# A change to a kernel

A Trainium2 kernel in Tile for eight cores. Each change is traced through the code before it is run; then its result is given, and at the end why.

## The inputs

From the reference program:

~~~python
kernel_name = 'mk_xattn_ffn_d1_seqx_r8_a43367'
~~~

The reference program's inputs, by name, type and shape, before any split over the cores:

~~~text
x: bfloat16 [64, 128, 128]
ctx_1024: bfloat16 [64, 77, 128]
L0_xattn_q_w: bfloat16 [128, 128]
L0_xattn_k_w: bfloat16 [128, 128]
L0_xattn_norm_w: bfloat16 [128]
L0_xattn_gate_w: bfloat16 [128, 128]
L0_xattn_gate_b: bfloat16 [128]
L0_ffn_gate_W: bfloat16 [128, 8]
L0_ffn_gate_b: bfloat16 [8]
L0_ffn_W1: bfloat16 [8, 128, 256]
L0_ffn_b1: bfloat16 [8, 256]
L0_ffn_W2: bfloat16 [8, 256, 128]
L0_ffn_b2: bfloat16 [8, 128]
L0_ffn_ln_gamma: bfloat16 [128]
L0_ffn_ln_beta: bfloat16 [128]
~~~

## The kernel

This version passes the check below.

~~~python
import math
import concourse.bass as bass
from concourse import mybir
BF = mybir.dt.bfloat16
F32 = mybir.dt.float32
U16 = mybir.dt.uint16
OP = mybir.AluOpType
AF = mybir.ActivationFunctionType
AX = mybir.AxisListType
NT = 8
S = 128
D = 128
K = 77
E = 8
GROUPS = ((0, 1, 2, 3), (4, 5, 6, 7))
CHUNKS = ((0, 1), (2, 3), (4, 5), (6,), (7,))
BANKS = 7
TICK, TICK0, ENTRY, FILL = 3.413, 1.64, 3080.0, 3500.0
CAPS = {"acc": 2, "h": 4, "a": 5}
LAT = {"V": 0.13, "A": 0.17, "PE": 0.2, "P": 0.1, "D": 1.35, "N": 0.0}
RANK = []
PICK = {}
def input_shard_spec():
    eight = ("core_a", "core_b", "hbm")
    return {"x": (eight, None, None), "ctx_1024": (eight, None, None)}
class PT:
    def __init__(self, shape, dtype, ring, name):
        self.shape, self.dtype, self.ring, self.name = shape, dtype, ring, name
        self.tile, self.bank = None, None
    def __getitem__(self, idx):
        return PV(self, idx)
class PV:
    def __init__(self, pt, idx):
        self.pt, self.idx = pt, idx
        n = 1
        idx = idx if isinstance(idx, tuple) else (idx,)
        idx = idx + (slice(None),) * (len(pt.shape) - len(idx))
        for i, (s, x) in enumerate(zip(pt.shape, idx)):
            if i and isinstance(x, slice):
                n *= len(range(*x.indices(s)))
        self.n = n
        self.dtype = pt.dtype
def width(v):
    if isinstance(v, PV):
        return v.n
    n = 1
    for s in v.shape[1:]:
        n *= s
    return n
def region(v):
    if isinstance(v, PV):
        return (v.pt, 0, 1, 0, 1)
    pitch = v.ap[0][0]
    off = v.offset
    p0 = off // pitch if pitch else 0
    f0 = off - p0 * pitch
    f1 = f0 + 1 + sum(s * (n - 1) for s, n in v.ap[1:])
    return (v.tensor.name, p0, p0 + max(1, v.ap[0][1]), f0, f1)
def is_view(v):
    return isinstance(v, PV) or (hasattr(v, "ap") and hasattr(v, "tensor"))
def cost(eng, m, out, ins, kw):
    n = width(out)
    w = max([n] + [width(i) for i in ins])
    ptr = sum(is_view(kw.get(k)) for k in ("scalar", "scalar1", "scalar2", "bias", "scale"))
    sb = not any(isinstance(i, PV) for i in ins + [out])
    bf = all(i.dtype == BF for i in ins + [out])
    if eng == "PE":
        return 0.000515 * columns(out, ins)
    if eng == "N":
        return 0.0
    if eng == "A":
        return 0.05 + 0.000835 * n + 0.093 * ptr + 0.044 * sb
    if eng == "P":
        if OP.pow in (kw.get("op"), kw.get("op1")):
            return 0.35 + 0.16 * n
        return (0.5 if ptr else 0.1 if bf else 0.18) + (0.00193 if bf else 0.00173) * n
    if m in ("bn_stats", "tensor_reduce"):
        return 0.065 + 0.00104 * w
    if m in ("max", "max_index", "bn_aggr", "reciprocal"):
        return 0.08
    if m == "tensor_scalar" and sb and bf:
        return 0.065 + 0.065 * ptr + 0.00027 * n
    if m == "tensor_tensor" and sb and bf:
        return 0.065 + 0.00053 * n
    if m == "tensor_scalar" and sb:
        return 0.065 + 0.065 * ptr + 0.0005 * n
    return 0.065 + 0.065 * ptr + 0.00104 * n
def columns(out, ins):
    n = width(out) * (2 if any(i.dtype == F32 for i in ins) else 1)
    return n if n > 64 else 190
class Clock:
    def __init__(self):
        self.count, self.hot = {}, {}
    def tick(self, t):
        return int((t - TICK0) // TICK)
    def streak(self, k):
        if k not in self.hot:
            self.hot[k] = self.streak(k - 1) + 1 if k > -3 and self.count.get(k - 1, 0.0) >= ENTRY else 0
        return self.hot[k]
    def rate(self, t):
        n = self.streak(self.tick(t))
        return 1 / 1200 if n == 0 else 1 / 2400 if n == 1 else 1 / 1950
    def run(self, t, cols, share):
        start = t
        while cols > 1e-6:
            k = self.tick(t)
            end = TICK0 + (k + 1) * TICK
            r = self.rate(t)
            n = min(cols, max((end - t) / r, 1e-3))
            self.count[k] = self.count.get(k, 0.0) + n * share
            t += n * r
            cols -= n
        return t - start
class Op:
    def __init__(self, **kw):
        self.__dict__.update(kw)
class Sched:
    def __init__(self):
        self.ops, self.hist, self.loaded = [], {}, {}
    def add(self, alts, reads, writes, tail=0.0, cols=0, share=1.0, extra=0.0, link=None):
        o = Op(alts=alts, preds={}, succs=[], idx=len(self.ops), pts=[], ready=0.0, tail=tail, cols=cols,
               share=share, extra=extra, link=link)
        for v, wr in [(r, False) for r in reads] + [(w, True) for w in writes]:
            key, p0, p1, f0, f1 = region(v)
            if isinstance(key, PT):
                if key not in o.pts:
                    o.pts.append(key)
            else:
                o.ready = max(o.ready, self.loaded.get(key, 0.0))
            h = self.hist.setdefault(key, [])
            for q, qw, a0, a1, b0, b1 in h:
                if (wr or qw) and a0 < p1 and p0 < a1 and b0 < f1 and f0 < b1 and q is not o:
                    o.preds[q.idx] = q
            if wr:
                h[:] = [x for x in h if not (p0 <= x[2] and x[3] <= p1 and f0 <= x[4] and x[5] <= f1) or x[0] is o]
            h.append((o, wr, p0, p1, f0, f1))
        for q in o.preds.values():
            q.succs.append(o)
        o.key = str(region(writes[0])[0]) if not isinstance(writes[0], PV) else writes[0].pt.name
        self.ops.append(o)
        return o
    def paths(self):
        for o in reversed(self.ops):
            e = o.alts[0][0]
            o.path = o.extra + min(a[1] for a in o.alts) + max(
                (s.path + (0.0 if e == s.alts[0][0] == "PE" else LAT[e]) for s in o.succs), default=o.tail)
    def plan(self, prio):
        clock = Clock()
        npred = [len(o.preds) for o in self.ops]
        choice = [None] * len(self.ops)
        end, eng = [0.0] * len(self.ops), [None] * len(self.ops)
        left, bank = {}, {}
        for o in self.ops:
            for pt in o.pts:
                left[pt] = left.get(pt, 0) + 1
        free = {e: 0.0 for e in LAT}
        bank_pt, bank_free = [None] * BANKS, [0.0] * BANKS
        live = {r: 0 for r in CAPS}
        cand, order, last = {}, [], 0.0
        def enter(o):
            out = []
            pick = choice[o.link.idx] if o.link else PICK.get(o.idx)
            for n, a in enumerate(o.alts):
                if pick not in (None, n):
                    continue
                t = o.ready
                for q in o.preds.values():
                    t = max(t, end[q.idx] + (0.0 if eng[q.idx] == a[0] == "PE" else LAT[eng[q.idx]]))
                out.append((t + o.extra, a, n))
            cand[o.idx] = (o, out)
        for o in self.ops:
            if not npred[o.idx]:
                enter(o)
        while cand:
            fr = min(((bank_free[k], k) for k in range(BANKS) if bank_pt[k] is None), default=None)
            opts = []
            for o, out in cand.values():
                tb = 0.0
                new = [pt for pt in o.pts if pt not in bank]
                if new:
                    if fr is None or live[new[0].ring] >= CAPS[new[0].ring]:
                        continue
                    tb = fr[0]
                if len(out) > 1:
                    t, a, n = min(((max(t, tb, free[a[0]]), a, n) for t, a, n in out),
                                  key=lambda x: x[0] + x[1][1] + (0.15 if x[1][0] == "V" else 0.0))
                else:
                    t, a, n = out[0]
                    t = max(t, tb, free[a[0]])
                opts.append((t, -prio[o.idx], o.idx, a, o, n))
            assert opts, "no operation can be placed"
            first = min(opts, key=lambda x: x[:3])
            t, _, _, a, o, n = min((x for x in opts if x[3][0] == first[3][0] and x[0] <= first[0] + 0.1),
                                key=lambda x: (x[1], x[0], x[2]))
            del cand[o.idx]
            choice[o.idx] = n
            if a[0] == "PE":
                f = max(free["PE"], 0.55)
                while f + 128 * clock.rate(f) <= t and clock.count.get(clock.tick(f), 0.0) < FILL:
                    f += clock.run(f, 128, 1.0)
                    order.append((None, None))
                dur = clock.run(t, o.cols, o.share)
                if t > f + 0.01:
                    dur += 200 * clock.rate(t)
            else:
                dur = a[1]
            eng[o.idx], end[o.idx] = a[0], t + dur
            o.t0, o.end = t, t + dur
            free[a[0]] = t + dur
            last = max(last, t + dur + o.tail)
            for pt in o.pts:
                if pt not in bank:
                    bank[pt] = fr[1]
                    bank_pt[fr[1]] = pt
                    live[pt.ring] += 1
                left[pt] -= 1
                k = bank[pt]
                bank_free[k] = max(bank_free[k], t + dur + LAT[a[0]])
                if not left[pt]:
                    bank_pt[k] = None
                    live[pt.ring] -= 1
            for s in o.succs:
                npred[s.idx] -= 1
                if not npred[s.idx]:
                    enter(s)
            order.append((o, a))
        return last, order, bank
    def run(self, filler):
        self.paths()
        last, order, bank = self.plan(RANK or [o.path for o in self.ops])
        for pt, k in bank.items():
            pt.bank = k
        for o, a in order:
            if o is None:
                filler()
            else:
                a[2]()
        return last
def kernel(tc, ins, outs):
    nc = tc.nc
    out = outs[0]
    sc = Sched()
    null = ("N", "copy", (), {})
    real = {"V": nc.vector, "A": nc.scalar, "PE": nc.tensor, "P": nc.gpsimd}
    def resolve(v):
        if isinstance(v, PV):
            pt = v.pt
            if pt.tile is None:
                pt.tile = psum.tile(list(pt.shape), pt.dtype, name=pt.name, tag=f"bank{pt.bank}")
            return pt.tile[v.idx]
        return v
    def alt(*choices, link=None):
        alts, reads, writes = [], [], []
        for eng, m, args, kw in choices:
            if eng == "N":
                alts.append(("N", 0.0, lambda: None))
                continue
            o = kw["out"] if "out" in kw else args[0]
            rd = [v for k, v in list(enumerate(args[1:])) + list(kw.items()) if k != "out" and is_view(v)]
            core = [v for k, v in list(enumerate(args[1:])) + list(kw.items())
                    if k not in ("out", "scalar", "scalar1", "scalar2", "bias", "scale") and is_view(v)]
            if m == "matmul" and not kw.get("start"):
                rd = rd + [o]
            def emit(eng=eng, m=m, args=args, kw=kw):
                i = getattr(real[eng], m)(*[resolve(v) for v in args], **{k: resolve(v) for k, v in kw.items()})
                tc.keep_in_program_order(i)
            alts.append((eng, cost(eng, m, o, core, kw), emit))
            reads += rd
            writes.append(o)
        if choices[0][0] == "PE":
            lhs = kw["lhsT"] if "lhsT" in kw else args[1]
            return sc.add(alts, reads, writes, cols=columns(o, core), share=lhs.shape[0] / 128)
        return sc.add(alts, reads, writes, link=link)
    def TT(**kw):
        return alt(("P", "tensor_tensor", (), kw), ("V", "tensor_tensor", (), kw))
    def TS(**kw):
        return alt(("V", "tensor_scalar", (), kw), ("P", "tensor_scalar", (), kw))
    def CP(**kw):
        return alt(("A", "copy", (), kw), ("V", "tensor_copy", (), kw))
    def STT(**kw):
        return ("V", "scalar_tensor_tensor", (), kw)
    def scaled(mid, src, scale, other, op, dst):
        h = alt(("A", "activation", (), dict(out=mid, in_=src, func=AF.Copy, scale=scale)), null)
        alt(("P", "tensor_tensor", (), dict(out=dst, in0=mid, in1=other, op=op)),
            STT(out=dst, in0=src, scalar=scale, in1=other, op0=OP.mult, op1=op), link=h)
    class Rec:
        def __init__(self, eng):
            self.eng = eng
        def __getattr__(self, m):
            return lambda *args, **kw: alt((self.eng, m, args, kw))
    V, A, PE, P = (Rec(e) for e in ("V", "A", "PE", "P"))
    with (
        tc.sbuf_pool(name="const", bufs=1) as cp,
        tc.psum_pool(name="psum", bufs=1) as psum,
    ):
        nc.scalar.preload_act_table_set("exp_and_others")
        x_p = [cp.tile([S, 2, D], BF, name=f"x_{p}") for p in range(4)]
        ctx_p = [cp.tile([K, 2, D + 1], BF, name=f"ctx_{p}") for p in range(4)]
        xr = ins["x"].rearrange("b s d -> s b d")
        cr = ins["ctx_1024"].rearrange("b s d -> s b d")
        qw = cp.tile([D, D], BF, name="qw")
        kw = cp.tile([D, D], BF, name="kw")
        gw = cp.tile([D, D], BF, name="gw")
        w_b = cp.tile([S, D], BF, name="w_b")
        gb_r = cp.tile([1, 2, D], BF, name="gb_r")
        gWb = cp.tile([D, E], BF, name="gWb")
        fgb_r = cp.tile([1, E], BF, name="fgb_r")
        b1c = cp.tile([128, E, 2], BF, name="b1c")
        b2r = cp.tile([E, D], BF, name="b2r")
        gam_b = cp.tile([S, D], BF, name="gam_b")
        bet_b = cp.tile([S, D], BF, name="bet_b")
        w1 = cp.tile([D, E, 256], BF, name="w1")
        w2 = cp.tile([128, E, 2, D], BF, name="w2")
        for p in range(4):
            nc.gpsimd.memset(ctx_p[p][:, :, D : D + 1], 1.0)
        def ld(q, tile, dst, src, t):
            q.dma_start(out=dst, in_=src)
            sc.loaded[tile[:].tensor.name] = t
        sy, ac = nc.sync, nc.scalar
        row = lambda n: ins[n].rearrange("(o p) -> o p", o=1)
        def ld_x(q, p, t):
            ld(q, x_p[p], x_p[p][:], xr[:, 2 * p : 2 * p + 2, :], t)
        def ld_c(q, p, t):
            ld(q, ctx_p[p], ctx_p[p][:, :, 0:D], cr[:, 2 * p : 2 * p + 2, :], t)
        ld_x(sy, 0, 2.52)
        ld_x(ac, 1, 3.02)
        ld(sy, w_b, w_b[:], ins["L0_xattn_norm_w"][:].partition_broadcast(S), 3.2)
        ld(ac, qw, qw[:], ins["L0_xattn_q_w"][:, :], 3.56)
        ld(sy, kw, kw[:], ins["L0_xattn_k_w"][:, :], 3.78)
        ld_c(ac, 0, 4.32)
        ld_c(sy, 1, 4.54)
        ld(ac, gw, gw[:], ins["L0_xattn_gate_w"][:, :], 5.76)
        ld_x(sy, 2, 5.06)
        ld_x(ac, 3, 6.66)
        for j in range(2):
            ld(sy, gb_r, gb_r[:, j, :], row("L0_xattn_gate_b"), 5.8)
        ld_c(sy, 2, 6.88)
        ld_c(sy, 3, 7.16)
        ld(sy, gWb, gWb[:], ins["L0_ffn_gate_W"][:, :], 7.38)
        ld(sy, fgb_r, fgb_r[:], row("L0_ffn_gate_b"), 7.7)
        ld(sy, w1, w1[:], ins["L0_ffn_W1"].rearrange("e d h -> d e h"), 9.63)
        ld(sy, b1c, b1c[:], ins["L0_ffn_b1"].rearrange("e (p c) -> p e c", c=2), 10.08)
        ld(sy, w2, w2[:], ins["L0_ffn_W2"].rearrange("e (p c) d -> p e c d", c=2), 11.64)
        ld(sy, b2r, b2r[:], ins["L0_ffn_b2"][:, :], 11.65)
        ld(sy, bet_b, bet_b[:], ins["L0_ffn_ln_beta"][:].partition_broadcast(S), 11.83)
        ld(sy, gam_b, gam_b[:], ins["L0_ffn_ln_gamma"][:].partition_broadcast(S), 12.01)
        ident = cp.tile([128, 128], BF, name="ident")
        ident32 = cp.tile([128, 128], F32, name="ident32")
        ones = cp.tile([128, 128], BF, name="ones")
        cmask = cp.tile([128, 128], BF, name="cmask")
        mhalf = cp.tile([128, 8], F32, name="mhalf")
        ohid = cp.tile([64, 1], F32, name="ohid")
        offd = cp.tile([128, E, E], BF, name="offd")
        rl_m = cp.tile([128, E, 2, 64], BF, name="rl_m")
        sel = cp.tile([E, 64], BF, name="sel")
        n_p = [cp.tile([S, 2, D + 1], BF, name=f"n_{p}") for p in range(4)]
        nc.vector.memset(ones[:], 1.0)
        nc.vector.memset(mhalf[:], -0.5)
        nc.vector.memset(cmask[:], 0.0)
        nc.vector.memset(rl_m[:], 0.0)
        nc.vector.memset(sel[:], 0.0)
        nc.vector.memset(offd[:], -1.0)
        for p in range(4):
            nc.gpsimd.memset(n_p[p][:, :, D : D + 1], 1.0)
        nc.gpsimd.affine_select(
            out=ident[:], in_=ones[:], compare_op=OP.is_equal, fill=0.0, base=0,
            pattern=[[-1, 128]], channel_multiplier=1,
        )
        nc.gpsimd.affine_select(
            out=cmask[:], in_=cmask[:], compare_op=OP.is_ge, fill=-1e30, base=0,
            pattern=[[-1, 128]], channel_multiplier=1,
        )
        nc.gpsimd.tensor_copy(out=ident32[:], in_=ident[:])
        for q in (0, 32):
            nc.gpsimd.iota(ohid[q : q + 32, :], pattern=[[0, 1]], base=0, channel_multiplier=1,
                           allow_small_or_imprecise_dtypes=True)
        nc.gpsimd.affine_select(out=offd[:], in_=offd[:], compare_op=OP.not_equal, fill=0.0, base=0,
                                pattern=[[1, E], [-1, E]], channel_multiplier=0)
        count = [0]
        def ps(shape, dt, ring="a"):
            count[0] += 1
            return PT(shape, dt, ring, f"ps{count[0]}")
        def T(shape, dt, name):
            return cp.tile(shape, dt, name=name)
        a_ps = ps([D, D], F32)
        PE.matmul(a_ps[:], lhsT=qw[:], rhs=kw[:], start=True, stop=True)
        a_s = T([D, D], BF, "a_s")
        alt(("A", "mul", (), dict(out=a_s[:], in_=a_ps[:], mul=1.0 / math.sqrt(D))),
            ("V", "tensor_scalar", (), dict(out=a_s[:], in0=a_ps[:], scalar1=1.0 / math.sqrt(D), scalar2=None,
                                            op0=OP.mult)))
        gT_ps = ps([D, D], BF)
        PE.transpose(gT_ps[:], gw[:], ident[:])
        gwT = T([D, D], BF, "gwT")
        CP(out=gwT[:], in_=gT_ps[:])
        x1_p = [T([S, 2, D], F32, f"x1_{p}") for p in range(4)]
        xb_p = [T([S, 2, D], F32, f"xb_{p}") for p in range(4)]
        xn_p = [T([S, 2, D], F32, f"xn_{p}") for p in range(4)]
        mine_p = [T([S, 2, D], BF, f"mine_{p}") for p in range(4)]
        hc_p = [T([S, 2, D], F32, f"hc_{p}") for p in range(4)]
        def stats(src, name):
            mv = T([S, 2, 2], F32, name)
            st = T([S, 2, 6], F32, name + "st")
            for i in range(2):
                V.bn_stats(out=st[:, i, :], in_=src[:, i, :])
            for i in range(2):
                V.bn_aggr(out=mv[:, i, :], in_=st[:, i, :])
            return mv
        def attn_pair(p):
            R = range(2)
            x, ctx_a, n_aug, x1, xn = x_p[p], ctx_p[p], n_p[p], x1_p[p], xn_p[p]
            def U(shape, dt, name):
                return T(shape, dt, f"{name}{p}")
            mv = stats(x, f"mva{p}")
            vv = U([S, 2, 2], F32, "vv")
            TS(out=vv[:, :, 0], in0=mv[:, :, 1], scalar1=1e-5, scalar2=None, op0=OP.add)
            TS(out=vv[:, :, 1], in0=mv[:, :, 1], scalar1=1.0 + 1e-6, scalar2=1e-11,
                            op0=OP.mult, op1=OP.add)
            ra = U([S, 2], F32, "ra")
            V.reciprocal(out=ra[:], in_=vv[:, :, 0])
            TT(out=vv[:, :, 1], in0=vv[:, :, 1], in1=ra[:], op=OP.mult)
            rs = U([S, 2, 2], F32, "rs")
            P.tensor_tensor(out=rs[:].rearrange("s a b -> s (a b)"),
                            in0=vv[:].rearrange("s a b -> s (a b)"), in1=mhalf[:, 0:4], op=OP.pow)
            nm = U([S, 2], F32, "nm")
            V.scalar_tensor_tensor(out=nm[:], in0=mv[:, :, 0], scalar=-1.0, in1=rs[:, :, 0],
                                   op0=OP.mult, op1=OP.mult)
            h32 = U([S, 2, D], F32, "h32_")
            hc = hc_p[p]
            for i in R:
                alt(("V", "tensor_scalar", (), dict(out=h32[:, i, :], in0=x[:, i, :], scalar1=rs[:, i, 0:1],
                                                    scalar2=nm[:, i : i + 1], op0=OP.mult, op1=OP.add)),
                    ("A", "activation", (), dict(out=h32[:, i, :], in_=x[:, i, :], func=AF.Identity,
                                                 scale=rs[:, i, 0:1], bias=nm[:, i : i + 1])))
                scaled(hc[:, i, :], h32[:, i, :], rs[:, i, 1:2], w_b[:], OP.mult, n_aug[:, i, 0:D])
            xh = U([S, 2, D], F32, "xh")
            TT(out=xh[:], in0=x[:], in1=h32[:], op=OP.add)
            nT_ps = ps([D, 2, 208], BF)
            for i in R:
                PE.transpose(nT_ps[:, i, 0:S], n_aug[:, i, 0:D], ident[:])
                PE.transpose(nT_ps[:, i, S : S + K], ctx_a[:, i, 0:D], ident[0:K, 0:K])
            vpT = U([D, 2, S + K + 3], BF, "vpT")
            CP(out=vpT[:, :, 0 : S + K], in_=nT_ps[:, :, 0 : S + K])
            g_ps = ps([D, 2, S], F32)
            PE.matmul(g_ps[:], lhsT=a_s[:], rhs=vpT[:, :, 0:S], start=True, stop=True)
            GT = U([D, 2, S], BF, "GT")
            CP(out=GT[:], in_=g_ps[:])
            l_ps = ps([S, 2, 256], F32)
            for i in R:
                PE.matmul(l_ps[:, i, 0:S], lhsT=GT[:, i, :], rhs=vpT[:, i, 0:S], start=True, stop=False)
                PE.matmul(l_ps[:, i, 0:S], lhsT=ident[:], rhs=cmask[:], start=False, stop=True)
                PE.matmul(l_ps[:, i, S : S + K], lhsT=GT[:, i, :], rhs=vpT[:, i, S : S + K],
                          start=True, stop=True)
            negm = U([S, 2], BF, "negm")
            V.tensor_reduce(out=negm[:], in_=l_ps[:, :, 0 : S + K], axis=AX.X, op=OP.max, negate=True)
            hT_ps = ps([D, 2, S], F32)
            for i in R:
                PE.transpose(hT_ps[:, i, :], h32[:, i, :], ident32[:])
            hT = U([D, 2, S], BF, "hT")
            alt(("A", "copy", (), dict(out=hT[:], in_=hT_ps[:])),
                ("V", "tensor_copy", (), dict(out=hT[:], in_=hT_ps[:])))
            lt_ps = ps([S, 2, 2, S], F32)
            for i in R:
                PE.matmul(lt_ps[:, 0, i, :], lhsT=vpT[:, i, 0:S], rhs=GT[:, i, :], start=(i == 0), stop=False,
                          skip_group_check=True)
                PE.matmul(lt_ps[:, 0, i, :], lhsT=cmask[:], rhs=ident[:], start=False, stop=False,
                          skip_group_check=True)
                PE.matmul(lt_ps[0:K, 1, i, :], lhsT=vpT[:, i, S : S + K], rhs=GT[:, i, :],
                          start=False, stop=False, skip_group_check=True)
            for i in R:
                nb = negm[:, i : i + 1]
                PE.matmul(lt_ps[:, 0, i, :], lhsT=nb.to_broadcast([S, S]), rhs=ident[:], start=False, stop=True,
                          skip_group_check=True)
                PE.matmul(lt_ps[0:K, 1, i, :], lhsT=nb.to_broadcast([S, K]), rhs=ident[:], start=False, stop=True,
                          skip_group_check=True)
            pT = U([S, 2, 2, S], BF, "pT")
            A.activation(out=pT[:, 0, :, :], in_=lt_ps[:, 0, :, :], func=AF.Exp)
            A.activation(out=pT[0:K, 1, :, :], in_=lt_ps[0:K, 1, :, :], func=AF.Exp)
            al_ps = ps([S, 2, D], F32)
            for i in R:
                PE.matmul(al_ps[:, i, :], lhsT=hT[:, i, :], rhs=gwT[:], start=(i == 0), stop=False,
                          skip_group_check=True)
            PE.matmul(al_ps[:], lhsT=ones[0:1, :], rhs=gb_r[:], start=False, stop=True, skip_group_check=True)
            th = U([S, 2, D], F32, "th")
            A.activation(out=th[:], in_=al_ps[:], func=AF.Tanh, scale=0.5)
            pv_ps = ps([S, 2, 256], F32)
            for i in R:
                PE.matmul(pv_ps[:, i, 0 : D + 1], lhsT=pT[:, 0, i, :], rhs=n_aug[:, i, :],
                          start=True, stop=False)
                PE.matmul(pv_ps[:, i, 0 : D + 1], lhsT=pT[0:K, 1, i, :], rhs=ctx_a[:, i, :],
                          start=False, stop=True)
            rl = U([S, 2], F32, "rl")
            V.reciprocal(out=rl[:], in_=pv_ps[:, :, D])
            dd = U([S, 2, D], F32, "dd")
            for i in R:
                scaled(hc[:, i, :], pv_ps[:, i, 0:D], rl[:, i : i + 1], h32[:, i, :], OP.subtract, dd[:, i, :])
            V.scalar_tensor_tensor(out=dd[:], in0=th[:], scalar=1.0, in1=dd[:], op0=OP.add, op1=OP.mult)
            V.scalar_tensor_tensor(out=x1[:], in0=dd[:], scalar=0.5, in1=xh[:], op0=OP.mult, op1=OP.add)
            mv2 = stats(x1, f"mvf{p}")
            rs2 = U([S, 2], F32, "rs2")
            l2 = U([S, 2], F32, "l2")
            TS(out=l2[:], in0=mv2[:, :, 1], scalar1=1e-5, scalar2=None, op0=OP.add)
            P.tensor_tensor(out=rs2[:], in0=l2[:], in1=mhalf[:, 0:2], op=OP.pow)
            nm2 = U([S, 2], F32, "nm2")
            V.scalar_tensor_tensor(out=nm2[:], in0=mv2[:, :, 0], scalar=-1.0, in1=rs2[:], op0=OP.mult, op1=OP.mult)
            for i in R:
                alt(("V", "tensor_scalar", (), dict(out=xn[:, i, :], in0=x1[:, i, :], scalar1=rs2[:, i : i + 1],
                                                    scalar2=nm2[:, i : i + 1], op0=OP.mult, op1=OP.add)),
                    ("A", "activation", (), dict(out=xn[:, i, :], in_=x1[:, i, :], func=AF.Identity,
                                                 scale=rs2[:, i : i + 1], bias=nm2[:, i : i + 1])))
            TT(out=xb_p[p][:], in0=x1[:], in1=bet_b[:].unsqueeze(1).to_broadcast([S, 2, D]),
                            op=OP.add)
        b1f = T([128, E, 2], F32, "b1f")
        r1 = T([128, E * 2], BF, "r1")
        corr = T([64, D], BF, "corr")
        def ffn_consts():
            P.tensor_copy(out=b1f[:], in_=b1c[:])
            TS(out=r1[:], in0=b1c[:].rearrange("p e c -> p (e c)"), scalar1=0.0, scalar2=None,
                            op0=OP.max)
            P.tensor_copy(out=sel[:, 0:E], in_=ident[0:E, 0:E])
            P.tensor_copy(out=sel[:, 32 : 32 + E], in_=ident[0:E, 0:E])
            for c in range(2):
                for base in (0, 32):
                    TT(
                        out=rl_m[:, :, c, base : base + E],
                        in0=r1[:].rearrange("p (e c) -> p e c", c=2)[:, :, c : c + 1].to_broadcast([128, E, E]),
                        in1=offd[:], op=OP.mult)
            c_ps = ps([64, D], F32)
            PE.matmul(c_ps[:], lhsT=sel[:], rhs=b2r[:], start=True, stop=False)
            for e in range(E):
                for c in range(2):
                    PE.matmul(c_ps[:], lhsT=rl_m[:, e, c, :], rhs=w2[:, e, c, :], start=False,
                              stop=(e == E - 1 and c == 1))
            CP(out=corr[:], in_=c_ps[:])
            V.tensor_tensor(out=corr[32:64, :], in0=c_ps[32:64, :], in1=corr[32:64, :], op=OP.subtract)
        def xn_t(t):
            return xn_p[t // 2][:, t % 2, :]
        class G:
            def __init__(self, g):
                self.g, self.tiles, self.n = g, GROUPS[g], len(GROUPS[g])
                self.N = self.n * S
            def T(self, shape, dt, name):
                return T(shape, dt, f"{name}_g{self.g}")
            def gate(self):
                n, N, T = self.n, self.N, self.T
                x_ps = ps([D, N], F32)
                for i, t in enumerate(self.tiles):
                    PE.transpose(x_ps[:, i * S : (i + 1) * S], xn_t(t), ident32[:])
                xT = self.xT = T([D, N], BF, "xT")
                xlo = T([D, N], BF, "xlo")
                CP(out=xT[:], in_=x_ps[:])
                V.tensor_tensor(out=xlo[:], in0=x_ps[:], in1=xT[:], op=OP.subtract)
                g_ps = ps([S, n, E], F32)
                for i in range(n):
                    PE.matmul(g_ps[:, i, :], lhsT=xT[:, i * S : (i + 1) * S], rhs=gWb[:], start=(i == 0), stop=False,
                              skip_group_check=True)
                    PE.matmul(g_ps[:, i, :], lhsT=ones[0:1, :], rhs=fgb_r[:], start=False, stop=False,
                              skip_group_check=True)
                for i in range(n):
                    PE.matmul(g_ps[:, i, :], lhsT=xlo[:, i * S : (i + 1) * S], rhs=gWb[:], start=False, stop=True,
                              skip_group_check=True)
                mx = T([S, n, E], F32, "mx")
                mi = T([S, n, E], U16, "mi")
                for i in range(n):
                    V.max(out=mx[:, i, :], in_=g_ps[:, i, :])
                for i in range(n):
                    V.max_index(out=mi[:, i, :], in_max=mx[:, i, :], in_values=g_ps[:, i, :])
                idx = T([S, 2, n], BF, "idx")
                V.tensor_copy(out=idx[:].rearrange("s r n -> s n r"), in_=mi[:, :, 0:2])
                idxB = self.idxB = T([128, 2, N], BF, "idxB")
                ohT = self.ohT = T([64, 2, N], BF, "ohT")
                for r in range(2):
                    i_ps = ps([S, N], F32)
                    for i in range(n):
                        PE.matmul(i_ps[:, i * S : (i + 1) * S], lhsT=idx[:, r, i : i + 1].to_broadcast([S, 128]),
                                  rhs=ident[:], start=True, stop=True)
                    alt(("A", "copy", (), dict(out=idxB[:, r, :], in_=i_ps[:])),
                        ("V", "tensor_copy", (), dict(out=idxB[:, r, :], in_=i_ps[:])))
                    TS(out=ohT[:, r, :], in0=idxB[0:64, r, :], scalar1=ohid[:], scalar2=None, op0=OP.is_equal)
                self.masks()
                ge = T([S, n, E], F32, "ge")
                TT(out=ge[:], in0=mx[:], in1=mx[:, :, 0:1].to_broadcast([S, n, E]), op=OP.subtract)
                A.activation(out=ge[:], in_=ge[:], func=AF.Exp)
                vals = self.vals = T([S, n, 2], F32, "vals")
                V.tensor_reduce(out=vals[:, :, 0:1], in_=ge[:], axis=AX.X, op=OP.add)
                V.reciprocal(out=vals[:, :, 0:1], in_=vals[:, :, 0:1])
                TT(out=vals[:, :, 1:2], in0=ge[:, :, 1:2], in1=vals[:, :, 0:1], op=OP.mult)
            def masks(self):
                self.mk = []
                for ep in range(E // 2):
                    mk = self.T([128, 2, 2, self.N], BF, f"mk{ep}")
                    for j in range(2):
                        V.tensor_scalar(out=mk[:, :, j, :], in0=self.idxB[:], scalar1=float(2 * ep + j),
                                        scalar2=None, op0=OP.is_equal)
                    self.mk.append(mk)
            def masked(self, src, r):
                for ep in range(E // 2):
                    mk = self.mk[ep][:, r, :, :]
                    TT(out=mk, in0=mk, in1=src.unsqueeze(1).to_broadcast([D, 2, self.N]), op=OP.mult)
                return [mk[:, r, :, :] for mk in self.mk]
            def experts(self, r, mks, consume, lo, hi):
                M = hi - lo
                per = 512 // M
                for e in range(E):
                    mk = mks[e // 2]
                    hh = self.T([128, 2, M], BF, f"hh{r}{e}{lo}")
                    for c in range(2):
                        if c % per == 0:
                            hps = ps([128, per, M], F32, "h")
                        PE.matmul(hps[:, c % per, :], lhsT=w1[:, e, c::2], rhs=mk[:, e % 2, lo:hi],
                                  start=True, stop=True)
                        bias = b1f[:, e, c : c + 1]
                        alt(("A", "activation", (), dict(out=hh[:, c, :], in_=hps[:, c % per, :], func=AF.Relu,
                                                         bias=bias)),
                            ("V", "tensor_scalar", (), dict(out=hh[:, c, :], in0=hps[:, c % per, :], scalar1=bias,
                                                            scalar2=0.0, op0=OP.add, op1=OP.max)))
                    consume(e, hh)
            def round1(self):
                N, T = self.N, self.T
                acc = ps([128, N], F32, "acc")
                def consume(e, hh):
                    for c in range(2):
                        PE.matmul(acc[:], lhsT=w2[:, e, c, :], rhs=hh[:, c, :], start=(e == 0 and c == 0), stop=False)
                self.experts(0, self.masked(self.xT[:], 0), consume, 0, N)
                PE.matmul(acc[:], lhsT=corr[:], rhs=self.ohT[:, 0, :], start=False, stop=True)
                self.bT = T([D, N], BF, "bT")
                V.scalar_tensor_tensor(out=self.bT[:], in0=acc[:], scalar=0.5, in1=self.xT[:], op0=OP.mult, op1=OP.add)
                self.e1T = T([D, N], BF, "e1T")
                CP(out=self.e1T[:], in_=acc[:])
            def prep2(self):
                n, T = self.n, self.T
                e1_ps = ps([S, n, D], BF)
                for i in range(n):
                    PE.transpose(e1_ps[:, i, :], self.e1T[:, i * S : (i + 1) * S], ident[:])
                self.z = T([S, n, D], F32, "z")
                for i, t in enumerate(self.tiles):
                    scaled(hc_p[t // 2][:, t % 2, :], e1_ps[:, i, :], self.vals[:, i, 0:1], xn_t(t), OP.add, self.z[:, i, :])
                self.mks, self.acc = self.masked(self.bT[:], 1), {}
            def round2(self, i0, i1):
                acc = ps([S, i1 - i0, D], F32, "acc")
                for i in range(i0, i1):
                    self.acc[i] = acc[:, i - i0, :]
                def consume(e, hh):
                    for c in range(2):
                        for i in range(i0, i1):
                            PE.matmul(self.acc[i], lhsT=hh[:, c, (i - i0) * S : (i - i0 + 1) * S], rhs=w2[:, e, c, :],
                                      start=(e == 0 and c == 0 and i == i0), stop=(e == E - 1 and c == 1),
                                      skip_group_check=True)
                    if e == 0:
                        for i in range(i0, i1):
                            PE.matmul(self.acc[i], lhsT=self.ohT[:, 1, i * S : (i + 1) * S], rhs=corr[:],
                                      start=False, stop=False, skip_group_check=True)
                self.experts(1, self.mks, consume, i0 * S, i1 * S)
            def final(self, i0, i1):
                z, vals, n = self.z, self.vals, i1 - i0
                mvz = self.T([S, n, 2], F32, f"mvz{i0}")
                stz = self.T([S, n, 6], F32, f"stz{i0}")
                rz = self.T([S, n], F32, f"rz{i0}")
                for j, i in enumerate(range(i0, i1)):
                    t = self.tiles[i]
                    scaled(hc_p[t // 2][:, t % 2, :], self.acc[i], vals[:, i, 1:2], z[:, i, :], OP.add, z[:, i, :])
                    V.bn_stats(out=stz[:, j, :], in_=z[:, i, :])
                    V.bn_aggr(out=mvz[:, j, :], in_=stz[:, j, :])
                TS(out=rz[:], in0=mvz[:, :, 1], scalar1=1e-5, scalar2=None, op0=OP.add)
                P.tensor_tensor(out=rz[:], in0=rz[:], in1=mhalf[:, 0:n], op=OP.pow)
                for j, i in enumerate(range(i0, i1)):
                    t = self.tiles[i]
                    dst, xb = mine_p[t // 2][:, t % 2, :], xb_p[t // 2][:, t % 2, :]
                    nz, zi, m, r = self.T([S, 1], F32, f"nz{i}"), z[:, i, :], mvz[:, j, 0:1], rz[:, j : j + 1]
                    h = alt(STT(out=nz[:], in0=m, scalar=-1.0, in1=r, op0=OP.mult, op1=OP.mult), null, null)
                    alt(("A", "activation", (), dict(out=zi, in_=zi, func=AF.Identity, scale=r, bias=nz[:])), null,
                        ("P", "tensor_scalar", (), dict(out=zi, in0=zi, scalar1=m, scalar2=r, op0=OP.subtract,
                                                        op1=OP.mult)), link=h)
                    gam = ("P", "tensor_tensor", (), dict(out=zi, in0=zi, in1=gam_b[:], op=OP.mult))
                    alt(gam, STT(out=zi, in0=zi, scalar=m, in1=gam_b[:], op0=OP.subtract, op1=OP.mult), gam, link=h)
                    fin = ("P", "tensor_tensor", (), dict(out=dst, in0=zi, in1=xb, op=OP.add))
                    alt(fin, STT(out=dst, in0=zi, scalar=r, in1=xb, op0=OP.mult, op1=OP.add), fin, link=h)
                    for ch in CHUNKS:
                        if ch[-1] == t:
                            send(ch)
        every = [T([S, 8, len(ch) * D], BF, f"every{ch[0]}") for ch in CHUNKS]
        outv = out.rearrange("(r b) s d -> s r b d", r=8)
        token = T([1, 16], F32, "token")
        with tc.collective(
            replica_groups=[list(range(8))], shared_outs=[t[:] for t in every], sems=len(CHUNKS)
        ) as cc:
            def send(ch):
                k = CHUNKS.index(ch)
                b = ch[0] % 2
                src = mine_p[ch[0] // 2][:, b : b + len(ch), :]
                def emit():
                    inc = cc.remote_dma_broadcast_einops(
                        every[k][:], src.rearrange("p b d -> p (b d)"), remote_sem=cc.sems[k],
                        repeat="R p f -> S p R f")
                    cc.wait_inc(cc.sems[k], inc, acquire=[every[k][:]])
                sc.add([("P", 0.1, emit)], [src], [token[:, k : k + 1]])
                sc.add([("D", 0.728 * len(ch), lambda: None)], [token[:, k : k + 1]], [every[k][:]], extra=0.3)
                for i, t in enumerate(ch):
                    def store(i=i, t=t):
                        tc.keep_in_program_order(
                            nc.sync.dma_start(out=outv[:, :, t, :], in_=every[k][:, :, i * D : (i + 1) * D]))
                    sc.add([("D", 1.456, store)], [every[k][:]], [token[:, 8 + t : 9 + t]], tail=1.44)
            g0, g1 = G(0), G(1)
            for p in range(4):
                attn_pair(p)
            ffn_consts()
            for g in (g0, g1):
                g.gate()
                g.round1()
                g.prep2()
            g0.round2(0, 4)
            g0.final(0, 2)
            g0.final(2, 4)
            g1.round2(0, 2)
            g1.final(0, 2)
            g1.round2(2, 4)
            g1.final(2, 4)
            warm = psum.tile([128, 128], F32, name="warm", tag="warm")
            print("MAKESPAN", sc.run(lambda: tc.keep_in_program_order(
                nc.tensor.matmul(warm[:], lhsT=ones[:], rhs=ones[:], start=True, stop=True))))
~~~

## The check

Each version is built for the chip and then run in the instruction-level simulator with its race detector on. The run must end, and the outputs must be finite and agree with the reference within bounds. A version can fail by a data race, a semaphore race, a deadlock, NaN or inf, wrong values, a read of memory that it has not written, or a refusal by the build. The simulator fills memory that was never written with NaN and refuses most reads of bytes that still belong to an earlier tile. Tile gives a tile its slot at its first write; tiles of one tag take their slots in the order in which the code first writes them, while other ready work may be reordered; a deadlock over slots is found when the kernel is built.

## Change 1, to the kernel above

~~~diff
--- before.py
+++ after.py
@@ -1,6 +1,8 @@
 import math
 import concourse.bass as bass
 from concourse import mybir
+from concourse.libnrt import PhysicalAddress
+from concourse.replica_groups import get_dma_mask_from_physical, logical_to_physical_core_id
 BF = mybir.dt.bfloat16
 F32 = mybir.dt.float32
 U16 = mybir.dt.uint16
@@ -677,28 +679,35 @@
                     for ch in CHUNKS:
                         if ch[-1] == t:
                             send(ch)
-        every = [T([S, 8, len(ch) * D], BF, f"every{ch[0]}") for ch in CHUNKS]
-        outv = out.rearrange("(r b) s d -> s r b d", r=8)
+        every = [nc.dram_tensor(f"every{ch[0]}", [len(ch), 8, S, D], BF) for ch in CHUNKS]
+        outv = out.rearrange("(r b) s d -> r s b d", r=8)
+        everyt = [T([1, 16], F32, f"everyt{i}") for i in range(len(CHUNKS))]
         token = T([1, 16], F32, "token")
         with tc.collective(
-            replica_groups=[list(range(8))], shared_outs=[t[:] for t in every], sems=len(CHUNKS)
+            replica_groups=[list(range(8))], shared_outs=[t[:, :, :, :] for t in every], sems=len(CHUNKS)
         ) as cc:
             def send(ch):
                 k = CHUNKS.index(ch)
                 b = ch[0] % 2
                 src = mine_p[ch[0] // 2][:, b : b + len(ch), :]
+                dst = every[k][:, :, :, :]
                 def emit():
-                    inc = cc.remote_dma_broadcast_einops(
-                        every[k][:], src.rearrange("p b d -> p (b d)"), remote_sem=cc.sems[k],
-                        repeat="R p f -> S p R f")
-                    cc.wait_inc(cc.sems[k], inc, acquire=[every[k][:]])
+                    for arm in tc.SwitchCoreId([mybir.EngineType.Pool], n=128):
+                        rank = arm.logical % 8
+                        phys = logical_to_physical_core_id(arm.logical - rank)
+                        root = PhysicalAddress.from_phys(phys, node_id=0)
+                        for i in range(len(ch)):
+                            cc.remote_dma(dst[i, rank, :, :], src[:, i, :], remote_sem=cc.sems[k], pid=root.pnc,
+                                          routing_id=root.rid, dma_engine_mask=get_dma_mask_from_physical(int(arm) % 128, phys))
+                        if rank == 0:
+                            cc.wait_inc(cc.sems[k], 96 * len(ch), acquire=[dst])
                 sc.add([("P", 0.1, emit)], [src], [token[:, k : k + 1]])
-                sc.add([("D", 0.728 * len(ch), lambda: None)], [token[:, k : k + 1]], [every[k][:]], extra=0.3)
+                sc.add([("D", 0.728 * len(ch), lambda: None)], [token[:, k : k + 1]], [everyt[k][:]], extra=0.3)
                 for i, t in enumerate(ch):
                     def store(i=i, t=t):
                         tc.keep_in_program_order(
-                            nc.sync.dma_start(out=outv[:, :, t, :], in_=every[k][:, :, i * D : (i + 1) * D]))
-                    sc.add([("D", 1.456, store)], [every[k][:]], [token[:, 8 + t : 9 + t]], tail=1.44)
+                            nc.sync.dma_start(out=outv[:, :, t, :], in_=every[k][i, :, :, :]))
+                    sc.add([("D", 1.456, store)], [everyt[k][:]], [token[:, 8 + t : 9 + t]], tail=1.44)
             g0, g1 = G(0), G(1)
             for p in range(4):
                 attn_pair(p)
~~~

### Trace

1. The hunks, in the diff's order.
 - Imports: adds `PhysicalAddress`, `get_dma_mask_from_physical` and `logical_to_physical_core_id`. No memory is touched.
 - `every`: five SBUF tiles `[S, 8, len(ch)*D]` become five DRAM tensors `[len(ch), 8, S, D]`. `outv` changes from `s r b d` to `r s b d`. Five `[1, 16]` F32 tiles `everyt0..4` are added.
 - `shared_outs` now names the DRAM tensors. `sems` stays at 5.
 - `send`: the broadcast becomes a per-core switch on Pool, with one `cc.remote_dma` per tile to the root, and a `wait_inc` of `96 * len(ch)` only where `rank == 0`.
 - Scheduler records: `every[k][:]` is replaced by `everyt[k][:]`.
 - Store: the source becomes `every[k][i, :, :, :]`.

2. Space. The five old tiles held 8 × 8 tiles × 128 × 2 bytes = 16 KiB per partition, and that leaves SBUF. The added tiles are five of 64 payload bytes per partition, plus padding. Demand falls. The DRAM tensors total 8 × 8 × 128 × 128 × 2 bytes = 2 MiB per core, far under the HBM size.

3. Shapes. For chunk (0, 1), k = 0, b = 0, and `src` is `mine_p[0][:, 0:2, :]`. `dst[i, rank, :, :]` is `[128, 128]` BF and `src[:, i, :]` is `[128, 128]` BF, so they match. For chunk (6,), b = 0 and `mine_p[3][:, 0:1, :]` is tile 6. For chunk (7,), b = 1 and `mine_p[3][:, 1:2, :]` is tile 7. The store writes `outv[:, :, t, :]`, shaped `[8, 128, 128]` as r, s, d, from `every[k][i]`, shaped `[8, S, D]`. Order and sizes agree, and row r·8 + t of the output gets sender r's tile t.

4. Could the store need a cast that SP may not do? The Trainium skill's DMA page reserves casts for GpSimd. The earlier store also went from a BF `every` to the same `out` on `nc.sync`, and the new source is still BF. The dtype pair is therefore identical, and the question does not arise from this change.

5. The private scheduler. `token[:, k]` is written by the send record, read by the transfer record, which writes `everyt[k]`; the store record reads `everyt[k]`. For k = 0 the order send, transfer, store survives. `region` needs a `tensor.name` and pitch, which the tiny SBUF tiles supply. No instruction touches `everyt`; it is a planning key only, just as `token` already was. So real ordering must come from `acquire=[dst]` and Tile's tracking.

6. Who increments what on the root? Each of the eight cores runs `cc.remote_dma(...)` `len(ch)` times with `remote_sem=cc.sems[k]`. The wait is 96 for one tile and 192 for two, so an average of 12 per sender and tile. The skill says an ordinary DMA adds 16, which would give 128 per tile. Here a `dma_engine_mask` is chosen per physical core, so the count may depend on the mask's population. `get_dma_mask_from_physical` is not printed, so the sum cannot be formed. If the true sum were 128, the wait at 96 could pass before all data landed; if it were 96, it is exact. This stays open and carries no verdict.

7. Who gets data? For every arm, `phys = logical_to_physical_core_id(arm.logical - rank)`. With logical 0, rank 0 and the root is core 0. With logical 3, rank 3 and the root is core 0. With logical 7, rank 7 and the root is core 0. All eight senders therefore target core 0's `every[k]`, slots `[i, 0..7]`. On core 0 all eight slots of each tile are filled by distinct ranks, with no overlap.

8. Now cores 1 to 7. Which instruction writes their own `every[k]`? The removed line was `cc.remote_dma_broadcast_einops(every[k][:], ...)`, which filled every core's copy. Its replacement names one pid, the root's. No memset, local copy or other DMA writes `every` anywhere. On cores 1 to 7 these DRAM bytes have no writer.

9. Do cores 1 to 7 read them? The store is `nc.sync.dma_start(out=outv[:, :, t, :], in_=every[k][i, :, :, :])`, emitted by `sc.add([("D", 1.456, store)], ...)`. It stands outside the `for arm in tc.SwitchCoreId(...)` body and has no rank condition, so every core runs it. Core 3 at t = 0 copies its own `every[0][0]`, 8 × 128 × 128 elements that nobody wrote, into its `out`. The middle trip t = 3 (k = 1, i = 1) and the last t = 7 (k = 4, i = 0) do the same. Could a wait close this? Their arms have no `wait_inc`, and no wait could help, because no data is ever sent there.

10. Could `every` on cores 1 to 7 be the same memory as core 0's? The skill gives HBM as shared by a pair of cores, but the code addresses the root through `pid` and `routing_id`, which distinguishes per-core copies. The printed lines give no aliasing.

11. What shows? Never-written memory is filled with NaN. The store is a plain copy without arithmetic, so cores 1 to 7 finish with `out` entirely NaN. `input_shard_spec` shards only `x` and `ctx_1024`, and `outv` covers all r, so each core's `out` is a full replicated result, as the passing version produced. Whether the check compares every core's copy or only the root's is not printed. If only the root's, those NaN could go unseen.

12. Deadlock. Cores 1 to 7 do not wait on `cc.sems`, and core 0 waits for the senders. No cycle is visible.

13. Weighing. The certain fault is the unconditional store on seven cores from DRAM that has lost its writer; it happens on every schedule and puts NaN in their outputs. The count of 96 is unresolved and depends on unseen mask code. An unwritten-read report is the nearest alternative label, but with NaN fill and a plain copy the expected first sign is non-finite output. The forecast is NaN, with some room for a pass if only the root's output is examined.

Verdict before the run: it produces NaN or inf (chance of passing: 27 in 100).

### Result

The version produced NaN or inf.

~~~text
concourse.bass_interp.WorkerFailure: Worker process crashed during simulation: 5 (exit code 1)
Worker 5 raised bass_rust.NonfiniteError: every0 has 131072 nan elements, 100%
~~~

## Trying a fix

Steps 8 and 9 found it: worker 5's store reads `every[0][i]`, 8 × 128 × 128 = 131072 elements, all NaN. Every core stores a complete `out`, so a repair must deliver all slots everywhere, for every chunk; guarding the store would leave seven outputs unwritten.

~~~diff
--- before.py
+++ after.py
@@ -693,13 +693,10 @@
                 dst = every[k][:, :, :, :]
                 def emit():
-                    for arm in tc.SwitchCoreId([mybir.EngineType.Pool], n=128):
-                        rank = arm.logical % 8
-                        phys = logical_to_physical_core_id(arm.logical - rank)
-                        root = PhysicalAddress.from_phys(phys, node_id=0)
-                        for i in range(len(ch)):
-                            cc.remote_dma(dst[i, rank, :, :], src[:, i, :], remote_sem=cc.sems[k], pid=root.pnc,
-                                          routing_id=root.rid, dma_engine_mask=get_dma_mask_from_physical(int(arm) % 128, phys))
-                        if rank == 0:
-                            cc.wait_inc(cc.sems[k], 96 * len(ch), acquire=[dst])
+                    inc = 0
+                    for i in range(len(ch)):
+                        inc += cc.remote_dma_broadcast_einops(
+                            every[k][i, :, :, :], src[:, i, :], remote_sem=cc.sems[k],
+                            repeat="R p f -> S R p f")
+                    cc.wait_inc(cc.sems[k], inc, acquire=[dst])
                 sc.add([("P", 0.1, emit)], [src], [token[:, k : k + 1]])
                 sc.add([("D", 0.728 * len(ch), lambda: None)], [token[:, k : k + 1]], [everyt[k][:]], extra=0.3)
~~~

Each sender now pushes each tile into its rank's slot on all eight cores, and one wait per chunk counts both broadcasts, 32 for two tiles and 16 for one, before the store. The DRAM staging and its layout stay. The new risk is the broadcast's acceptance of a DRAM destination and of the pattern with `R` before `p`; a refusal or a different count is possible, though a pass is somewhat likelier. Chance of passing: 60 in 100.

The patched version passed the check.

The run confirms, in the simulator and not on a chip, that `every[k]` is filled before each store and that the broadcast accepts a DRAM destination. The patch cures the fault and keeps the DRAM staging, but gives up the gather to one root; the names imported for it now stand unused. "must deliver all slots everywhere" is too strong: no printed line says that every core's `out` is compared.

## Why change 1 failed

The deciding rule comes from the check: memory never written is NaN, and a plain copy that reads it as bfloat16 stops the run. A destination in a remote write is filled only on the core that the write names. Before the change `cc.remote_dma_broadcast_einops` named all eight cores, so the store, which has no rank condition, found data everywhere.

On a chip the non-root cores would copy stale bytes into their `out`.

The trace in hindsight. The forecast was right. Steps 7 to 9 decided it: one root receives, nobody else's `every` is written, and the store has no rank condition.

Step 11 is false in "cores 1 to 7 finish with `out` entirely NaN": the run stopped on worker 5 at `every0`. Step 13's "the expected first sign is non-finite output" misses for the same reason: the named tensor is the store's source. Step 11's "those NaN could go unseen" and step 13's room for a pass fall with it, since the read of `every0` itself raised, whichever outputs are compared.

Step 11's doubt about which copies are compared stays open, since the patched version fills and stores every core's copy. Step 6's doubt over 96 stays open too: the patched version takes its count from the broadcasts. Step 10's separate copies fit the message.

Step 12's "Cores 1 to 7 do not wait on `cc.sems`" is false: `wait_inc` only announces a count, and the store after the arms waits on every core for the largest count announced in any arm. The join pads the other arms up to that count, so the non-root stores were released without data and step 12's finding of no cycle stands.

To carry over. When an all-core broadcast becomes a send to one root, check each later read of the receive buffer for a rank condition, since the other cores' copies have lost their writer.
